# A change to a kernel

A Trainium2 kernel in Tile for eight cores. Each change is traced through the code before it is run; then its result is given, and at the end why.

## The inputs

From the reference program:

~~~python
kernel_name = 'mk_pixart_resid_d1_seqx_r8_8ba66b'
~~~

The reference program's inputs, by name, type and shape, before any split over the cores:

~~~text
x: bfloat16 [128, 64, 128]
cond_1024: bfloat16 [128, 128]
ctx_1024: bfloat16 [128, 64, 128]
L0_xcond_attn1_wq: bfloat16 [128, 1024]
L0_xcond_attn1_wk: bfloat16 [128, 1024]
L0_xcond_attn1_wv: bfloat16 [128, 1024]
L0_xcond_attn1_wo: bfloat16 [1024, 128]
L0_xcond_attn1_bo: bfloat16 [128]
L0_xcond_attn2_wq: bfloat16 [128, 1024]
L0_xcond_attn2_wk: bfloat16 [128, 1024]
L0_xcond_attn2_wv: bfloat16 [128, 1024]
L0_xcond_attn2_wo: bfloat16 [1024, 128]
L0_xcond_attn2_bo: bfloat16 [128]
L0_xcond_ff_w1: bfloat16 [128, 1024]
L0_xcond_ff_b1: bfloat16 [1024]
L0_xcond_ff_w2: bfloat16 [512, 128]
L0_xcond_ff_b2: bfloat16 [128]
L0_xcond_norm1_w: bfloat16 [128, 256]
L0_xcond_norm1_b: bfloat16 [256]
L0_xcond_norm2_w: bfloat16 [128, 256]
L0_xcond_norm2_b: bfloat16 [256]
L0_xcond_norm3_w: bfloat16 [128, 256]
L0_xcond_norm3_b: bfloat16 [256]
L0_ffn_wqkv: bfloat16 [24, 128]
L0_ffn_w1: bfloat16 [8, 704, 128]
L0_ffn_w2: bfloat16 [8, 128, 352]
~~~

## The kernel

This version passes the check below. Lines that stand in the diff are not repeated here, as marked.

~~~python
import numpy as np
import concourse.bass as bass
import concourse.tile as tile
from concourse import mybir
from concourse.kernels.custom_comms import mesh
dt = mybir.dt
A = mybir.AluOpType
AF = mybir.ActivationFunctionType
AX = mybir.AxisListType
F32, F32R, F16, BF16, U32 = dt.float32, dt.float32r, dt.float16, dt.bfloat16, dt.uint32
NG, NE, NF = 4, 8, 352
EPS = 1e-5
FO = (0, 128, 224)
def input_shard_spec():
    s = (("core_a", "core_b", "hbm"), None, None)
    return {"x": s, "ctx_1024": s, "cond_1024": s[:2]}
def kernel(tc, ins, outs):
    nc = tc.nc
    out = outs[0]
    W = {k[len("L0_xcond_"):]: v for k, v in ins.items() if k.startswith("L0_xcond_")}
    x, cond, ctx = ins["x"], ins["cond_1024"], ins["ctx_1024"]
    xf = x[:, :, :].rearrange("b s d -> (b s) d")
    cf = ctx[:, :, :].rearrange("b s d -> (b s) d")
    import contextlib
    st = contextlib.ExitStack()
    with st:
        cp = st.enter_context(tc.tile_pool(name="const", bufs=1))
        gp = st.enter_context(tc.tile_pool(name="grp", bufs=2))
        sp = st.enter_context(tc.tile_pool(name="small", bufs=3))
        pp = st.enter_context(tc.tile_pool(name="ps", bufs=8, space=bass.MemoryType.PSUM))
        def psum(name="ps", dtype=F32, n=512):
# ... lines 32 to 39 stand in the diff
        condT = const([128, 16], BF16, "condT")
        nc.scalar.dma_start_transpose(out=condT[:], in_=cond[:, :])
        def wload(name, eng, shape=None, ap=None):
            t = const(shape or [128, 1024], BF16, name)
            eng.dma_start(out=t[:], in_=ap if ap is not None else W[name][:, :])
            return t
        nw, nb, wts, rows = {}, {}, {}, {}
        def load_norm(i, eng):
            nw[i] = wload(f"norm{i}_w", eng, [128, 256])
            nb[i] = wload(f"norm{i}_b", eng, [128, 2], W[f"norm{i}_b"][:].rearrange("(h p) -> p h", p=128))
        def load_row(nm, eng):
            rows[nm] = const([128, 128], BF16, "r" + nm)
            eng.dma_start(out=rows[nm][:], in_=W[nm][:].partition_broadcast(128))
        load_norm(1, nc.scalar)
        wvr = gp.tile([128, 2, 1024], BF16, name="wvr", tag="P")
        def load_attn(i, what):
            for c in what:
                if c == "v":
                    nc.sync.dma_start(out=wvr[:, i - 1], in_=W[f"attn{i}_wv"][:, :])
                elif c == "o":
                    wts["o", i] = wload(f"attn{i}_wo", nc.sync, [128, 8, 128], W[f"attn{i}_wo"][:, :].rearrange("(hp p) d -> p hp d", p=128))
                else:
                    wts[c, i] = wload(f"attn{i}_w{c}", nc.sync)
        load_attn(1, "k")
        load_attn(1, "q")
        load_attn(1, "v")
        nc.scalar.dma_start(out=x0[:, 2:], in_=xr[:, 2:])
        load_row("attn1_bo", nc.sync)
        load_attn(1, "o")
        ctxT = const([128, 1024], BF16, "ctxT")
        KB = [const([128, 2, 8, 2, 64, 4], BF16, "KB0")]
        VB = [const([128, 2, 2, 4, 2, 64, 4], BF16, "VB0")]
        K2B = [KB[0][:, i].bitcast(F16) for i in range(2)]
        V2B = [VB[0][:, i].bitcast(F16) for i in range(2)]
        flat = lambda t: t[:].rearrange("p a b c k d -> p (a b c k d)").bitcast(F32)
# ... lines 75 to 85 stand in the diff
            for h in range(2):
                nc.tensor.matmul(ps[:, h * 16:h * 16 + 16], lhsT=nw[i][:, h * 128:h * 128 + 128], rhs=condT[:], start=True, stop=True)
            e = const([128, 2, 16], F32, f"emb{i}")
            b1 = const([128, 2], F32, f"embb{i}")
            nc.gpsimd.tensor_copy(b1[:], nb[i][:])
            nc.gpsimd.tensor_scalar(b1[:, 0:1], b1[:, 0:1], 1.0, None, A.add)
# ... lines 92 to 112 stand in the diff
            ps = psum("nT")
            for i, n in enumerate(tiles):
                nc.tensor.transpose(ps[:, i * 128:(i + 1) * 128], n[:], ident[:])
            return ps
        def adaln(g, which, ps):
            e = emb[which]
            sc = e[:, 0, g * 4:g * 4 + 4]
            sh = e[:, 1, g * 4:g * 4 + 4]
            v = lambda ap: ap.rearrange("p (b q) -> p b q", b=4)
            t1 = sp.tile([128, 256], F32, name="t1", tag="t1", bufs=2)
# ... lines 123 to 132 stand in the diff
        def two(ap):
            return ap.rearrange("p (c q) -> p c q", c=2)
        wvp = {}
        def permute_wv(i, eng):
            wvp[i] = const([128, 2, 2, 64, 4], BF16, f"wvp{i}")
            wr = wvr[:, i - 1].rearrange("d (b a h x) -> d h b x a", b=2, a=4, h=2)
            for h2 in range(2):
                for hb in range(2):
                    eng.tensor_copy(wvp[i][:, h2, hb], wr[:, h2, hb])
        def wv_half(i, h2):
            return wvp[i][:, h2].rearrange("d b x a -> d (b x a)")
        def kperm(ap):
            return ap.rearrange("p c k b -> p c b k")
        def stat(ap):
            return ap.rearrange("p s k -> p (s k)")
        def residual_bias(g, row, extra=None):
            r = sp.tile([128, 2, 128], F32, name="resb", tag="resb", bufs=3)
            for i in range(2):
                t = g * 2 + i
                nc.gpsimd.tensor_tensor(r[:, i, :], xl[:, t, :], rows[row][:], A.add)
                if extra is not None:
                    nc.gpsimd.tensor_tensor(r[:, i, :], r[:, i, :], extra[:, t, :], A.add)
            return r
        st8 = {}
        late = []
        def flush():
            while late:
# ... lines 160 to 270 stand in the diff
            b = slice(j * 64, j * 64 + 64)
            for hp in range(8):
                o = s[:, hp * 64:(hp + 1) * 64]
                if which == 1:
# ... lines 275 to 281 stand in the diff
            o = psum("o")
            for hp in range(8):
                rhs = P[:, j, hp * 64:(hp + 1) * 64]
                dst = o[:, hp * 64:(hp + 1) * 64]
                if which == 1:
                    for hl in range(2):
                        nc.tensor.matmul(dst, lhsT=stat(vb[:, hl, j % 2, j // 2 * 2 + hp // 4, :, :, hp % 4]), rhs=rhs, start=(hl == 0), stop=(hl == 1))
# ... lines 289 to 296 stand in the diff
            for j in range(4):
                s = score(which, g, j)
                nc.scalar.activation(e[:, j, :], s[:], AF.Exp, scale=0.125)
                if j:
                    zmm(j - 1)
                yield
            zmm(3)
            zs = sp.tile([8, 512], F32, name="zs", tag="zs", bufs=1)
# ... lines 305 to 314 stand in the diff
            OT = gp.tile([128, 2, 8, 256], BF16, name="OT", tag="OT")
            def norm(j):
                rb = psum("rb")
                nc.tensor.matmul(rb[:], lhsT=selb[:, j, :], rhs=r[:], start=True, stop=True)
                nc.vector.tensor_tensor(P[:, j, :], e[:, j, :].bitcast(F32), rb[:], A.mult)
            def value(j):
                o = pv(which, g, j, P)
                ov = o[:].rearrange("p (h q) -> p h q", h=8)
                split(OT[:, 0, :, j * 64:j * 64 + 64], OT[:, 1, :, j * 64:j * 64 + 64], ov)
            def proj(i):
                ps = psum("y")
                w = wts["o", which]
                for hp in range(8):
                    for hl in range(2):
                        nc.tensor.matmul(ps[:, :128], lhsT=OT[:, hl, hp, i * 128:(i + 1) * 128], rhs=w[:, hp, :],
                                         start=(hp == 0 and hl == 0), stop=(hp == 7 and hl == 1))
                nc.vector.tensor_tensor(xl[:, g * 2 + i, :], ps[:, :128], st8["res", which, g][:, i, :], A.add)
            norm(0)
            norm(1)
            yield
            value(0)
            norm(2)
            yield
            value(1)
            norm(3)
            yield
            value(2)
            proj(0)
            yield
            value(3)
            yield
            proj(1)
        def ffn(g):
            t0 = g * 2
            hT, res = st8["hT", 3, g], st8["res", 3, g]
            Fh = gp.tile([128, 2, 4, 256], BF16, name="Fh", tag="P")
            for c in range(4):
# ... lines 352 to 403 stand in the diff
            nc.vector.tensor_reduce(zz[:, :, :8], tn[:], AX.X, A.add)
            nc.vector.tensor_reduce(zz[:, :, 8:], dn[:], AX.X, A.add)
            nc.vector.reciprocal(zz[:, :, :8], zz[:, :, :8])
            lg = sp.tile([128, 2, 8], F32, name="lg", tag="lg", bufs=2)
            nc.vector.tensor_tensor(lg[:], zz[:, :, :8], zz[:, :, 8:], A.mult)
            m8 = sp.tile([128, 2, 8], F32, name="m8", tag="m8", bufs=2)
            i8 = sp.tile([128, 2, 8], U32, name="i8", tag="i8", bufs=2)
# ... lines 411 to 416 stand in the diff
            nc.gpsimd.tensor_tensor(sc[:, :, 0], m8[:, :, 0], m8[:, :, 1], A.subtract)
# ... lines 418 to 461 stand in the diff
        def send(g):
            a = allf[:, g]
            mesh.tile_mesh_allgather_device(tc, a, fin[:, 2 * g:2 * g + 2].rearrange("p t d -> p (t d)"), "R p f -> S p R f",
                                            replica_groups=[list(range(8))])
            for i in range(2):
                eng = nc.sync if i else nc.scalar
                eng.dma_start(out=of[:, :, 2 * g + i], in_=a[:, :, i * 128:(i + 1) * 128])
        def run(gen, n=10 ** 6):
# ... lines 470 to 569 stand in the diff
~~~

## The check

Each version is built for the chip and then run in the instruction-level simulator with its race detector on. The run must end, and the outputs must be finite and agree with the reference within bounds. A version can fail by a data race, a semaphore race, a deadlock, NaN or inf, wrong values, a read of memory that it has not written, or a refusal by the build. The simulator fills memory that was never written with NaN and refuses most reads of bytes that still belong to an earlier tile. Tile gives a tile its slot at its first write; tiles of one tag take their slots in the order in which the code first writes them, while other ready work may be reordered; a deadlock over slots is found when the kernel is built.

## Change 1, to the kernel above

~~~diff
--- before.py
+++ after.py
@@ -32,8 +32,6 @@
             return pp.tile([128, n], dtype, name=name, tag="ps")
         def const(shape, dtype, name):
             return cp.tile(shape, dtype, name=name)
-        def pe_sem():
-            pass
         x0 = const([128, 8, 128], BF16, "x0")
         xr = xf.rearrange("(t p) d -> p t d", p=128)
         nc.sync.dma_start(out=x0[:, :2], in_=xr[:, :2])
@@ -75,11 +73,12 @@
         flat7 = lambda t: t[:].rearrange("p a b c d k e -> p (a b c d k e)").bitcast(F32)
         mhalf = const([128, 4], F32, "mhalf")
         nc.gpsimd.memset(mhalf[:], -0.5)
-        io = sp.tile([128, 128], dt.int32, name="io", tag="nrm")
+        io = sp.tile([128, 128], dt.int32, name="io", tag="ic", bufs=1)
         nc.gpsimd.iota(io[:], pattern=[[1, 128]], base=0, channel_multiplier=-1)
         ident = const([128, 128], F32, "ident")
         nc.vector.tensor_scalar(ident[:], io[:], 0, None, A.is_equal)
-        nc.vector.memset(flat(KB[0]), 0.0)
+        nc.vector.memset(flat(KB[0])[:, :2048], 0.0)
+        nc.gpsimd.memset(flat(KB[0])[:, 2048:], 0.0)
         emb = {}
         def make_emb(i):
             ps = psum()
@@ -92,21 +91,22 @@
             for h in range(2):
                 nc.vector.tensor_scalar(e[:, h, :], ps[:, h * 16:h * 16 + 16], b1[:, h:h + 1], None, A.add)
             emb[i] = e
-        make_emb(1)
         xl = const([128, 8, 128], F32, "xl")
-        def ln_stats(src, n):
-            mv = sp.tile([128, 2, 2], F32, name="mv", tag="mv")
-            for i in range(n):
+        def ln_stats(src, tag="mv"):
+            mv = sp.tile([128, 2, 2], F32, name="mv", tag=tag)
+            for i in range(2):
                 s6 = sp.tile([128, 6], F32, name="s6", tag="s6")
                 nc.vector.bn_stats(s6[:], src(i))
                 nc.vector.bn_aggr(mv[:, i, :], s6[:])
+            return mv
+        def power(mv, mul, add, name):
             ve = sp.tile([128, 2], F32, name="ve", tag="ve")
-            nc.gpsimd.tensor_scalar(ve[:], mv[:, :, 1], EPS, None, A.add)
-            rs = sp.tile([128, 2], F32, name="rs", tag="rs")
+            nc.gpsimd.tensor_scalar(ve[:], mv[:, :, 1], mul, add, A.mult, A.add)
+            rs = sp.tile([128, 2], F32, name=name, tag=name)
             nc.gpsimd.tensor_tensor(rs[:], ve[:], mhalf[:, :2], A.pow)
-            return mv, rs
+            return rs
         def normed(i, src, mv, rs, name):
-            n = sp.tile([128, 128], F32, name=name, tag="nrm")
+            n = sp.tile([128, 128], F32, name=name, tag="nrm", bufs=4)
             nc.vector.tensor_scalar(n[:], src, mv[:, i, 0:1], rs[:, i:i + 1], A.subtract, A.mult)
             return n
         def transpose2(tiles):
@@ -123,10 +123,11 @@
             nc.vector.tensor_tensor(v(t1[:]), v(ps[:, :256]), sc[:, :, None].to_broadcast([128, 4, 64]), A.mult)
             t2 = sp.tile([128, 256], F32, name="t2", tag="t2", bufs=2)
             nc.gpsimd.tensor_tensor(v(t2[:]), v(t1[:]), sh[:, :, None].to_broadcast([128, 4, 64]), A.add)
-            hT = gp.tile([128, 2, 256], BF16, name="hT", tag="hT", bufs=3)
+            hT = gp.tile([128, 2, 256], BF16, name="hT", tag="hT", bufs=4)
+            st8["hT", which, g] = hT
+            yield
             nc.scalar.copy(hT[:, 0, :], t2[:])
             nc.gpsimd.tensor_tensor(hT[:, 1, :], t2[:], hT[:, 0, :], A.subtract)
-            return hT
         def split(dst_hi, dst_lo, ps):
             nc.scalar.copy(dst_hi, ps)
             nc.vector.tensor_tensor(dst_lo, ps, dst_hi, A.subtract)
@@ -160,111 +161,89 @@
                 late.pop()()
         def ln1(g):
             t0 = g * 2
-            mv, rs = ln_stats(lambda i: x0[:, t0 + i, :], 2)
-            v2 = sp.tile([128, 2], F32, name="v2", tag="v2")
-            nc.gpsimd.tensor_tensor(v2[:], rs[:], rs[:], A.mult)
-            nc.gpsimd.tensor_tensor(v2[:], v2[:], mv[:, :, 1], A.mult)
-            nc.gpsimd.tensor_scalar(v2[:], v2[:], EPS, None, A.add)
-            r2 = sp.tile([128, 2], F32, name="r2", tag="r2")
-            nc.gpsimd.tensor_tensor(r2[:], v2[:], mhalf[:, :2], A.pow)
-            nc.gpsimd.tensor_tensor(r2[:], r2[:], rs[:], A.mult)
+            mv = ln_stats(lambda i: x0[:, t0 + i, :])
+            r2 = power(mv, 1.0 + EPS, EPS * EPS, "r2")
+            yield
             ns = [normed(i, x0[:, t0 + i, :], mv, r2, "n1") for i in range(2)]
-            hT = adaln(g, 1, transpose2(ns))
+            yield
+            yield from adaln(g, 1, transpose2(ns))
+            yield
+            rs = power(mv, 1.0, EPS, "rs")
             for i in range(2):
                 nc.gpsimd.tensor_scalar(xl[:, t0 + i, :], x0[:, t0 + i, :], mv[:, i, 0:1], rs[:, i:i + 1], A.subtract, A.mult)
-            st8["hT", 1, g] = hT
             st8["res", 1, g] = residual_bias(g, "attn1_bo")
         def lnx(which, row, extra=None):
             def f(g):
                 t0 = g * 2
-                mv, rs = ln_stats(lambda i: xl[:, t0 + i, :], 2)
+                mv = ln_stats(lambda i: xl[:, t0 + i, :])
+                rs = power(mv, 1.0, EPS, "rs")
+                yield
                 ns = [normed(i, xl[:, t0 + i, :], mv, rs, "n2") for i in range(2)]
-                st8["hT", which, g] = adaln(g, which, transpose2(ns))
+                yield
+                yield from adaln(g, which, transpose2(ns))
+                yield
                 st8["res", which, g] = residual_bias(g, row, extra)
             return f
-        def pre1(g):
-            hT = st8["hT", 1, g]
-            Q = gp.tile([128, 2, 8, 256], BF16, name="Q", tag="Q")
-            Ks = gp.tile([128, 2, 8, 64, 4], BF16, name="Ks", tag="Ks", bufs=1)
-            Vs = gp.tile([128, 2, 2, 2, 2, 256], BF16, name="Vs", tag="Vs", bufs=1)
-            kb, vb = KB[0], VB[0]
-            st8["qkv", 1, g] = (Q, kb, vb)
-            for dst, w in ((Ks, wts["k", 1]), (Q, wts["q", 1])):
+        def kq(which, g):
+            one = which == 1
+            dt_ = BF16 if one else F16
+            n = 2 if one else 1
+            Q = gp.tile([128, n, 8, 256], dt_, name="Q", tag="Q")
+            Ks = gp.tile([128, n, 8, 64, 4], dt_, name="Ks", tag="Ks", bufs=1)
+            kb, vb = (KB[0], VB[0]) if one else (K2B[g % 2], V2B[g % 2])
+            st8["qkv", which, g] = (Q, kb, vb)
+            for dst, w in ((Ks, wts["k", which]), (Q, wts["q", which])):
+                if dst is Q or one:
+                    hT = st8["hT", which, g]
+                    rhs = [hT[:, 0, :], hT[:, 1, :]]
+                else:
+                    rhs = [ctxT[:, g * 256:g * 256 + 256]]
                 for c in range(4):
                     ps = psum("qk")
                     for k in range(2):
                         hp = 2 * c + k
-                        for hl in range(2):
-                            nc.tensor.matmul(ps[:, k * 256:(k + 1) * 256], lhsT=w[:, hp * 128:(hp + 1) * 128], rhs=hT[:, hl, :],
-                                             start=(hl == 0), stop=(hl == 1))
-                    hi, lo = (dst[:, hl, 2 * c:2 * c + 2] for hl in range(2))
+                        for r, x_ in enumerate(rhs):
+                            nc.tensor.matmul(ps[:, k * 256:(k + 1) * 256], lhsT=w[:, hp * 128:(hp + 1) * 128], rhs=x_,
+                                             start=(r == 0), stop=(r == len(rhs) - 1))
+                    parts = [dst[:, hl, 2 * c:2 * c + 2] for hl in range(n)]
+                    src = two(ps[:])
                     if dst is Ks:
-                        split(kperm(hi), kperm(lo), ps[:].rearrange("p (c b k) -> p c b k", c=2, b=4))
+                        parts = [kperm(p) for p in parts]
+                        src = ps[:].rearrange("p (c b k) -> p c b k", c=2, b=4)
+                    if one:
+                        split(*parts, src)
                     else:
-                        split(hi, lo, two(ps[:]))
+                        nc.scalar.copy(parts[0], src)
                     if dst is Ks and c == 3:
-                        for hl in range(2):
+                        for hl in range(n):
                             for h2 in range(2):
                                 pr = slice(h2 * 64, h2 * 64 + 64)
-                                nc.sync.dma_start(out=kb[pr, hl, :, h2], in_=Ks[pr, hl])
+                                nc.sync.dma_start(out=kb[pr, hl, :, h2] if one else kb[pr, :, h2], in_=Ks[pr, hl])
                     yield
+        def vv(which, g):
+            one = which == 1
+            n = 2 if one else 1
+            Vs = gp.tile([128, n, 2, 2, 2, 256], BF16 if one else F16, name="Vs", tag="Vs", bufs=1)
+            vb = st8["qkv", which, g][2]
             for h2 in range(2):
                 for i in range(2):
                     ps = psum("v")
-                    for hl in range(2):
-                        nc.tensor.matmul(ps[:], lhsT=hT[:, hl, i * 128:(i + 1) * 128], rhs=wv_half(1, h2), start=(hl == 0), stop=(hl == 1))
-                    split(Vs[:, 0, h2, i], Vs[:, 1, h2, i], two(ps[:]))
+                    for hl in range(n):
+                        l = st8["hT", 1, g][:, hl, i * 128:(i + 1) * 128] if one else ctxT[:, g * 256 + i * 128:g * 256 + i * 128 + 128]
+                        nc.tensor.matmul(ps[:], lhsT=l, rhs=wv_half(which, h2), start=(hl == 0), stop=(hl == n - 1))
+                    if one:
+                        split(Vs[:, 0, h2, i], Vs[:, 1, h2, i], two(ps[:]))
+                    else:
+                        nc.vector.tensor_copy(Vs[:, 0, h2, i], two(ps[:]))
                     yield
             def place():
                 for j in range(2):
                     for h2 in range(2):
-                        for hl in range(2):
-                            nc.sync.dma_start(out=vb[h2 * 64:h2 * 64 + 64, hl, j, :, h2].rearrange("p c x a -> p c (x a)"),
+                        for hl in range(n):
+                            dst = vb[h2 * 64:h2 * 64 + 64, hl, j, :, h2] if one else vb[h2 * 64:h2 * 64 + 64, j, :, h2]
+                            nc.sync.dma_start(out=dst.rearrange("p c x a -> p c (x a)"),
                                               in_=Vs[j * 64:j * 64 + 64, hl, h2].rearrange("p i c x -> p (i c) x"))
             late.append(place)
-        def pre2(g):
-            Ks = gp.tile([128, 8, 64, 4], F16, name="K2s", tag="Ks", bufs=1)
-            Vs = gp.tile([128, 2, 2, 2, 256], F16, name="V2s", tag="Vs", bufs=1)
-            Q = gp.tile([128, 8, 256], F16, name="Q2", tag="Q")
-            kb, vb = K2B[g % 2], V2B[g % 2]
-            st8["qkv", 2, g] = (Q, kb, vb)
-            gs = slice(g * 256, g * 256 + 256)
-            for c in range(4):
-                ps = psum("k2")
-                for k in range(2):
-                    hp = 2 * c + k
-                    nc.tensor.matmul(ps[:, k * 256:(k + 1) * 256], lhsT=wts["k", 2][:, hp * 128:(hp + 1) * 128], rhs=ctxT[:, gs], start=True, stop=True)
-                nc.scalar.copy(kperm(Ks[:, 2 * c:2 * c + 2]), ps[:].rearrange("p (c b k) -> p c b k", c=2, b=4))
-                if c == 3:
-                    for h2 in range(2):
-                        pr = slice(h2 * 64, h2 * 64 + 64)
-                        nc.sync.dma_start(out=kb[pr, :, h2], in_=Ks[pr])
-                yield
-            for h2 in range(2):
-                for i in range(2):
-                    ps = psum("v2")
-                    nc.tensor.matmul(ps[:], lhsT=ctxT[:, g * 256 + i * 128:g * 256 + i * 128 + 128], rhs=wv_half(2, h2), start=True, stop=True)
-                    nc.vector.tensor_copy(Vs[:, h2, i], two(ps[:]))
-                    yield
-            def place():
-                for j in range(2):
-                    for h2 in range(2):
-                        nc.sync.dma_start(out=vb[h2 * 64:h2 * 64 + 64, j, :, h2].rearrange("p c x a -> p c (x a)"),
-                                          in_=Vs[j * 64:j * 64 + 64, h2].rearrange("p i c x -> p (i c) x"))
-            if g == 0:
-                late.append(place)
-            else:
-                place()
-            hT = st8["hT", 2, g]
-            for c in range(4):
-                ps = psum("q2")
-                for k in range(2):
-                    hp = 2 * c + k
-                    for hl in range(2):
-                        nc.tensor.matmul(ps[:, k * 256:(k + 1) * 256], lhsT=wts["q", 2][:, hp * 128:(hp + 1) * 128], rhs=hT[:, hl, :],
-                                         start=(hl == 0), stop=(hl == 1))
-                nc.scalar.copy(Q[:, 2 * c:2 * c + 2, :], two(ps[:]))
-                yield
         def score(which, g, j):
             Q, kb, vb = st8["qkv", which, g]
             s = psum("s")
@@ -275,7 +254,7 @@
                     for n, (a, c) in enumerate(((0, 0), (0, 1), (1, 0))):
                         nc.tensor.matmul(o, lhsT=stat(kb[:, a, hp, :, :, j]), rhs=Q[:, c, hp, b], start=(n == 0), stop=(n == 2))
                 else:
-                    nc.tensor.matmul(o, lhsT=stat(kb[:, hp, :, :, j]), rhs=Q[:, hp, b], start=True, stop=True)
+                    nc.tensor.matmul(o, lhsT=stat(kb[:, hp, :, :, j]), rhs=Q[:, 0, hp, b], start=True, stop=True)
             return s
         def pv(which, g, j, P):
             Q, kb, vb = st8["qkv", which, g]
@@ -289,8 +268,9 @@
                 else:
                     nc.tensor.matmul(dst, lhsT=stat(vb[:, j % 2, j // 2 * 2 + hp // 4, :, :, hp % 4]), rhs=rhs, start=True, stop=True)
             return o
-        def main(which, g):
+        def scores(which, g, idx):
             e = gp.tile([128, 4, 512], F32R, name="e", tag="e")
+            st8["e", which, g] = e
             zps = psum("z")
             def zmm(j):
                 nc.tensor.matmul(zps[:], lhsT=selz[:, j, :], rhs=e[:, j, :], start=(j == 0), stop=(j == 3))
@@ -305,10 +285,14 @@
             nc.scalar.copy(zs[:], zps[:8, :])
             zr = sp.tile([128, 32], F32, name="zr", tag="zr", bufs=2)
             nc.sync.dma_start(out=zr[:], in_=zs[:].rearrange("r (c x) -> r c x", c=16))
+            st8["zr", which, g] = zr
+            yield
+        def values(which, g, idx):
+            e = st8["e", which, g]
             zi = sp.tile([128, 32], F32R, name="zi", tag="zi", bufs=2)
             with nc.allow_low_precision("rounded to the 12-bit matmul operand"):
-                nc.vector.reciprocal(zi[:], zr[:])
-            r = rz[g % 2]
+                nc.vector.reciprocal(zi[:], st8["zr", which, g][:])
+            r = rz[idx % 2]
             nc.sync.dma_start(out=r[:8, :].bitcast(F32).rearrange("r (c x) -> r c x", c=16), in_=zi[:].bitcast(F32))
             yield
             P = gp.tile([128, 4, 512], F16, name="P", tag="P")
@@ -352,52 +336,57 @@
                 ps = psum("u")
                 for k in (1, 0):
                     for hl in range(2):
-                        nc.tensor.matmul(ps[:, k * 256:(k + 1) * 256], lhsT=ffw1[:, (k * 4 + c) * 128:(k * 4 + c + 1) * 128], rhs=hT[:, hl, :],
+                        nc.tensor.matmul(ps[:, k * 256:(k + 1) * 256], lhsT=wts["ff1"][:, (k * 4 + c) * 128:(k * 4 + c + 1) * 128], rhs=hT[:, hl, :],
                                          start=(hl == 0), stop=(hl == 1))
                 gl = sp.tile([128, 256], F32, name="gl", tag="gl", bufs=2)
-                nc.scalar.activation(gl[:], ps[:, 256:], AF.Gelu, bias=fb[:, 4 + c:5 + c])
+                nc.scalar.activation(gl[:], ps[:, 256:], AF.Gelu, bias=wts["fb"][:, 4 + c:5 + c])
                 f32 = sp.tile([128, 256], F32, name="f32", tag="f32", bufs=2)
-                nc.vector.scalar_tensor_tensor(f32[:], ps[:, :256], fb[:, c:c + 1], gl[:], A.add, A.mult)
+                nc.vector.scalar_tensor_tensor(f32[:], ps[:, :256], wts["fb"][:, c:c + 1], gl[:], A.add, A.mult)
+                yield
                 nc.scalar.copy(Fh[:, 0, c, :], f32[:])
-                nc.gpsimd.tensor_tensor(Fh[:, 1, c, :], f32[:], Fh[:, 0, c, :], A.subtract)
-                yield
+                eng = nc.gpsimd if c % 2 else nc.vector
+                eng.tensor_tensor(Fh[:, 1, c, :], f32[:], Fh[:, 0, c, :], A.subtract)
+            yield
             for i in range(2):
                 ps = psum("y")
                 for c in range(4):
                     for hl in range(2):
-                        nc.tensor.matmul(ps[:, :128], lhsT=Fh[:, hl, c, i * 128:(i + 1) * 128], rhs=ffw2[:, c, :],
+                        nc.tensor.matmul(ps[:, :128], lhsT=Fh[:, hl, c, i * 128:(i + 1) * 128], rhs=wts["ff2"][:, c, :],
                                          start=(c == 0 and hl == 0), stop=(c == 3 and hl == 1))
                 nc.vector.tensor_tensor(xl[:, t0 + i, :], ps[:, :128], res[:, i, :], A.add)
-                yield
+            yield
         hN = const([128, 2, 1024], BF16, "hN")
-        sw = const([128, 8, 8], F32, "sw")
+        sw = const([128, 8, 8], F16, "sw")
         def gate(g):
             t0 = g * 2
-            mv, rs = ln_stats(lambda i: xl[:, t0 + i, :], 2)
+            mv = ln_stats(lambda i: xl[:, t0 + i, :])
+            rs = power(mv, 1.0, EPS, "rs")
+            yield
             ns = [normed(i, xl[:, t0 + i, :], mv, rs, "n4") for i in range(2)]
             gs = slice(g * 256, g * 256 + 256)
             ps = transpose2(ns)
             split(hN[:, 0, gs], hN[:, 1, gs], ps[:, :256])
+            yield
             mp = psum("m")
             for i in range(2):
                 for hl in range(2):
-                    nc.tensor.matmul(mp[:, i * 32:i * 32 + 32], lhsT=hN[:, hl, g * 256 + i * 128:g * 256 + i * 128 + 128], rhs=wg[:],
+                    nc.tensor.matmul(mp[:, i * 32:i * 32 + 32], lhsT=hN[:, hl, g * 256 + i * 128:g * 256 + i * 128 + 128], rhs=wts["wg"][:],
                                      start=(hl == 0), stop=(hl == 1))
-            yield
             m = sp.tile([128, 2, 32], F32, name="m", tag="m", bufs=2)
             nc.vector.tensor_copy(m[:], mp[:, :64].rearrange("p (i c) -> p i c", i=2))
             B4 = [128, 2, 8, 8]
             t4 = lambda nm: sp.tile(B4, F32, name=nm, tag="g" + nm, bufs=1)
             pr, tn, dn = t4("pr"), t4("tn"), t4("dn")
-            nc.gpsimd.tensor_tensor(pr[:], m[:, :, 0:8][:, :, :, None].to_broadcast(B4), m[:, :, 8:16][:, :, None, :].to_broadcast(B4), A.mult)
+            nc.vector.tensor_tensor(pr[:], m[:, :, 0:8][:, :, :, None].to_broadcast(B4), m[:, :, 8:16][:, :, None, :].to_broadcast(B4), A.mult)
             mx = sp.tile([128, 2, 8], F32, name="mx", tag="mx", bufs=2)
             nc.vector.tensor_reduce(mx[:], pr[:], AX.X, A.max)
-            nc.gpsimd.tensor_tensor(pr[:], pr[:], mx[:, :, :, None].to_broadcast(B4), A.subtract)
+            nc.vector.tensor_tensor(pr[:], pr[:], mx[:, :, :, None].to_broadcast(B4), A.subtract)
+            yield
             nc.scalar.activation(tn[:], pr[:], AF.Tanh, scale=0.5)
             nc.gpsimd.tensor_scalar(dn[:], tn[:], -1.0, 1.0, A.mult, A.add)
+            yield
             nc.vector.reciprocal(dn[:], dn[:])
-            nc.gpsimd.tensor_scalar(tn[:], tn[:], 1.0, None, A.add)
-            nc.gpsimd.tensor_tensor(tn[:], tn[:], dn[:], A.mult)
+            nc.vector.scalar_tensor_tensor(tn[:], tn[:], 1.0, dn[:], A.add, A.mult)
             nc.gpsimd.tensor_tensor(dn[:], tn[:], m[:, :, 24:32][:, :, None, :].to_broadcast(B4), A.mult)
             yield
             zz = sp.tile([128, 2, 16], F32, name="zz", tag="zz", bufs=2)
@@ -411,6 +400,7 @@
             for i in range(2):
                 nc.vector.max(m8[:, i], lg[:, i])
                 nc.vector.max_index(i8[:, i], m8[:, i], lg[:, i])
+            yield
             i8f = sp.tile([128, 2, 2], F32, name="i8f", tag="i8f", bufs=2)
             nc.gpsimd.tensor_copy(i8f[:], i8[:, :, :2])
             sc = sp.tile([128, 2, 2], F32, name="sc", tag="sc", bufs=2)
@@ -418,44 +408,54 @@
             nc.scalar.activation(sc[:, :, 1], sc[:, :, 0], AF.Tanh, scale=0.5)
             nc.gpsimd.tensor_scalar(sc[:, :, 0], sc[:, :, 1], 0.5, 0.5, A.mult, A.add)
             nc.gpsimd.tensor_scalar(sc[:, :, 1], sc[:, :, 1], -0.5, 0.5, A.mult, A.add)
+            yield
             s1 = sp.tile([128, 2, 2, 8], F32, name="s1", tag="s1", bufs=2)
             for i in range(2):
                 for k in range(2):
                     nc.vector.tensor_scalar(s1[:, i, k, :], icf[:, :8], i8f[:, i, k:k + 1], sc[:, i, k:k + 1], A.is_equal, A.mult)
-            nc.gpsimd.tensor_tensor(sw[:, t0:t0 + 2, :], s1[:, :, 0, :], s1[:, :, 1, :], A.add)
-            yield
+            nc.vector.tensor_tensor(sw[:, t0:t0 + 2, :], s1[:, :, 0, :], s1[:, :, 1, :], A.add)
+            yield
+            hs = gp.tile([128, 8, 256], BF16, name="hs", tag=("Q", "Q", "OT", "OT")[g])
+            st8["hs", g] = hs
+            for e in range(0, NE, 2):
+                ps = psum("sb")
+                for k in range(2):
+                    for i in range(2):
+                        nc.tensor.matmul(ps[:, k * 256 + i * 128:k * 256 + i * 128 + 128],
+                                         lhsT=sw[:, t0 + i, e + k:e + k + 1].to_broadcast([128, 128]), rhs=identb[:], start=True, stop=True)
+                sb = sp.tile([128, 512], F16, name="sb", tag="sb", bufs=2)
+                nc.scalar.copy(sb[:], ps[:])
+                nc.gpsimd.tensor_tensor(hs[:, e:e + 2, :], two(sb[:]), hN[:, 0, gs][:, None, :].to_broadcast([128, 2, 256]), A.mult)
+                yield
         fin = const([128, 8, 128], BF16, "fin")
         def moe(g):
             gs = slice(g * 256, g * 256 + 256)
+            hs = st8["hs", g]
+            py = [psum("ye") for i in range(2)]
             def down(e, Hs):
-                py = psum("ye")
                 for i in range(2):
-                    t = g * 2 + i
                     for c in range(3):
-                        nc.tensor.matmul(py[:, i * 128:(i + 1) * 128], lhsT=Hs[:, c, i * 128:(i + 1) * 128], rhs=w2T[:, c, e * 128:(e + 1) * 128],
-                                         start=(c == 0), stop=(c == 2))
-                    dst = fin if e == NE - 1 else xl
-                    nc.vector.scalar_tensor_tensor(dst[:, t, :], py[:, i * 128:(i + 1) * 128], sw[:, t, e:e + 1], xl[:, t, :], A.mult, A.add)
+                        nc.tensor.matmul(py[i][:, :128], lhsT=Hs[:, c, i * 128:(i + 1) * 128], rhs=wts["w2"][:, c, e * 128:(e + 1) * 128],
+                                         start=(e == 0 and c == 0), stop=(e == NE - 1 and c == 2))
             prev = None
             for e in range(NE):
-                base = e * 704
-                Hs = gp.tile([128, 3, 256], BF16, name="Hs", tag="Hs")
-                for c0, cn in ((0, 2), (2, 1)):
-                    pa, pg = psum("a"), psum("g")
-                    for half, ps in ((0, pa), (1, pg)):
-                        for c in range(cn):
-                            o = base + half * 352 + FO[c0 + c]
-                            nc.tensor.matmul(ps[:, c * 256:(c + 1) * 256], lhsT=w1T[:, o:o + 128], rhs=hN[:, 0, gs], start=True, stop=True)
-                    sa = sp.tile([128, 512], BF16, name="sa", tag="sa")
-                    n = cn * 256
-                    nc.scalar.activation(sa[:, :n], pa[:, :n], AF.Silu)
-                    nc.vector.tensor_tensor(Hs[:, c0:c0 + cn, :], pg[:, :n].rearrange("p (c q) -> p c q", c=cn),
-                                            sa[:, :n].rearrange("p (c q) -> p c q", c=cn), A.mult)
+                Hs = gp.tile([128, 3, 256], BF16, name="Hs", tag="Hs", bufs=3)
+                for c in range(3):
+                    ps = psum("ag")
+                    for half, x_ in ((0, hN[:, 0, gs]), (1, hs[:, e, :])):
+                        o = e * 704 + half * 352 + FO[c]
+                        nc.tensor.matmul(ps[:, half * 256:(half + 1) * 256], lhsT=wts["w1"][:, o:o + 128], rhs=x_, start=True, stop=True)
+                    sa = sp.tile([128, 256], BF16, name="sa", tag="sa")
+                    nc.scalar.activation(sa[:], ps[:, :256], AF.Silu)
+                    nc.vector.tensor_tensor(Hs[:, c, :], ps[:, 256:], sa[:], A.mult)
                 if prev:
                     down(*prev)
                 prev = (e, Hs)
                 yield
             down(*prev)
+            for i in range(2):
+                t = g * 2 + i
+                nc.vector.tensor_tensor(fin[:, t, :], py[i][:, :128], xl[:, t, :], A.add)
             yield
         of = out[:, :, :].rearrange("b s d -> (b s) d").rearrange("(r t p) d -> p r t d", r=8, t=8, p=128)
         allf = KB[0][:].rearrange("p a b c k d -> p (a b c k d)").rearrange("p (g r f) -> p g r f", g=4, r=8)
@@ -470,100 +470,143 @@
             for _ in range(n):
                 if next(gen, "end") == "end":
                     return
-        ln1(0)
-        permute_wv(1, nc.gpsimd)
-        nc.gpsimd.memset(flat7(VB[0]), 0.0)
-        ip = const([128, 1], dt.int32, "ip")
-        nc.gpsimd.iota(ip[:], pattern=[[0, 1]], base=0, channel_multiplier=1)
-        ic = sp.tile([128, 128], dt.int32, name="ic", tag="nrm")
-        nc.gpsimd.iota(ic[:], pattern=[[1, 128]], base=0, channel_multiplier=0)
-        ipf = const([128, 1], F32, "ipf")
-        nc.vector.tensor_copy(ipf[:], ip[:])
-        icf = const([128, 128], F32, "icf")
-        nc.vector.tensor_copy(icf[:], ic[:])
-        ph = const([128, 1], F32, "ph")
-        nc.vector.tensor_scalar(ph[:], ipf[:], 64.0, None, A.is_ge)
-        ch = sp.tile([128, 128], F32, name="ch", tag="nrm")
-        nc.vector.tensor_scalar(ch[:], icf[:], 64.0, None, A.is_ge)
-        selz = const([128, 4, 128], F32R, "selz")
-        selb = const([128, 4, 128], F32R, "selb")
-        for j in range(4):
-            pj = const([128, 1], F32, f"pj{j}")
-            nc.vector.tensor_scalar(pj[:], ph[:], float(2 * j), None, A.add)
-            nc.vector.tensor_scalar(selz[:, j, :], icf[:], pj[:, 0:1], None, A.is_equal)
-            cj = sp.tile([128, 128], F32, name=f"cj{j}", tag="cj", bufs=1)
-            nc.vector.tensor_scalar(cj[:], ch[:], float(2 * j), None, A.add)
-            nc.vector.tensor_scalar(selb[:, j, :], cj[:], ipf[:, 0:1], None, A.is_equal)
-        rz = []
-        for i in range(2):
-            t = const([128, 512], F32R, f"rz{i}")
-            nc.vector.tensor_scalar(t[:].rearrange("p (a b) -> p a b", a=4), icf[:, None, :].to_broadcast([128, 4, 128]), 0.0, None, A.mult)
-            rz.append(t)
-        run(pre1(0))
-        flush()
-        ln1(1)
-        def loads2():
-            nc.sync.dma_start_transpose(out=ctxT[:], in_=cf)
-            load_norm(2, nc.sync)
-            load_row("attn2_bo", nc.sync)
-            for c in "kvqo":
-                load_attn(2, c)
-            make_emb(2)
-            permute_wv(2, nc.gpsimd)
-        def loads3():
-            load_norm(3, nc.sync)
-            load_row("ff_b2", nc.sync)
-            make_emb(3)
-        loads2()
-        jobs = [(main, 1, g) for g in range(4)] + [(main, 2, g) for g in range(4)]
-        lns = [ln1] * 4 + [lnx(2, "attn2_bo")] * 4 + [lnx(3, "ff_b2", x0)] * 4
-        for i, (fn, which, g) in enumerate(jobs):
-            if i == 1:
-                loads3()
-                ffw1 = wload("ff_w1", nc.sync)
+        ET = mybir.EngineType
+        with tc.manual_schedule(engines={ET.Pool, ET.DVE, ET.SP}):
+            l0, l1 = ln1(0), ln1(1)
+            run(l0, 1)
+            make_emb(1)
+            run(l0, 3)
+            run(l1, 1)
+            run(l0, 1)
+            permute_wv(1, nc.gpsimd)
+            k0 = kq(1, 0)
+            run(k0, 2)
+            run(l1, 1)
+            run(k0, 2)
+            run(l1, 1)
+            run(k0, 1)
+            run(l1, 2)
+            run(k0)
+            nc.gpsimd.memset(flat7(VB[0]), 0.0)
+            ip = const([128, 1], dt.int32, "ip")
+            nc.gpsimd.iota(ip[:], pattern=[[0, 1]], base=0, channel_multiplier=1)
+            ic = sp.tile([128, 128], dt.int32, name="ic", tag="ic", bufs=1)
+            nc.gpsimd.iota(ic[:], pattern=[[1, 128]], base=0, channel_multiplier=0)
+            ipf = const([128, 1], F32, "ipf")
+            nc.gpsimd.tensor_copy(ipf[:], ip[:])
+            icf = const([128, 128], F32, "icf")
+            nc.gpsimd.tensor_copy(icf[:], ic[:])
+            ph = const([128, 1], F32, "ph")
+            nc.vector.tensor_scalar(ph[:], ipf[:], 64.0, None, A.is_ge)
+            ch = sp.tile([128, 128], F32, name="ch", tag="ch", bufs=1)
+            nc.vector.tensor_scalar(ch[:], icf[:], 64.0, None, A.is_ge)
+            selz = const([128, 4, 128], F32R, "selz")
+            selb = const([128, 4, 128], F32R, "selb")
+            for j in range(4):
+                pj = const([128, 1], F32, f"pj{j}")
+                nc.vector.tensor_scalar(pj[:], ph[:], float(2 * j), None, A.add)
+                nc.vector.tensor_scalar(selz[:, j, :], icf[:], pj[:, 0:1], None, A.is_equal)
+                cj = sp.tile([128, 128], F32, name=f"cj{j}", tag="cj", bufs=1)
+                nc.vector.tensor_scalar(cj[:], ch[:], float(2 * j), None, A.add)
+                nc.vector.tensor_scalar(selb[:, j, :], cj[:], ipf[:, 0:1], None, A.is_equal)
+            identb = const([128, 128], F16, "identb")
+            nc.gpsimd.tensor_copy(identb[:], ident[:])
+            rz = []
+            for i in range(2):
+                t = const([128, 512], F32R, f"rz{i}")
+                nc.vector.tensor_scalar(t[:].rearrange("p (a b) -> p a b", a=4), icf[:, None, :].to_broadcast([128, 4, 128]), 0.0, None, A.mult)
+                rz.append(t)
+        def loads(i):
+            if i == 0:
+                nc.sync.dma_start_transpose(out=ctxT[:], in_=cf)
+                load_norm(2, nc.sync)
+                load_row("attn2_bo", nc.sync)
+                for c in "kvqo":
+                    load_attn(2, c)
+                make_emb(2)
+                permute_wv(2, nc.gpsimd)
+            elif i == 1:
+                load_norm(3, nc.sync)
+                load_row("ff_b2", nc.sync)
+                make_emb(3)
+                wts["ff1"] = wload("ff_w1", nc.sync)
                 ffb1 = wload("ff_b1", nc.sync, [128, 8], W["ff_b1"][:].rearrange("(c p) -> p c", p=128))
-                ffw2 = wload("ff_w2", nc.sync, [128, 4, 128], W["ff_w2"][:, :].rearrange("(c p) d -> p c d", p=128))
-                fb = const([128, 8], F32, "fb")
-                nc.gpsimd.tensor_copy(fb[:], ffb1[:])
-            if i == 2:
-                wg = const([128, 32], BF16, "wg")
+                wts["ff2"] = wload("ff_w2", nc.sync, [128, 4, 128], W["ff_w2"][:, :].rearrange("(c p) d -> p c d", p=128))
+                wts["fb"] = const([128, 8], F32, "fb")
+                nc.gpsimd.tensor_copy(wts["fb"][:], ffb1[:])
+            elif i == 2:
+                wg = wts["wg"] = const([128, 32], BF16, "wg")
                 for r in (0, 8):
                     nc.sync.dma_start_transpose(out=wg[:, 2 * r:2 * r + 16], in_=ins["L0_ffn_wqkv"][r:r + 16, :])
-                w1T = const([128, NE * 704], BF16, "w1T")
+                w1T = wts["w1"] = const([128, NE * 704], BF16, "w1T")
                 w1f = ins["L0_ffn_w1"][:, :, :].rearrange("e f d -> (e f) d")
                 for q in range(4):
                     nc.sync.dma_start_transpose(out=w1T[:, q * 1408:(q + 1) * 1408], in_=w1f[q * 1408:(q + 1) * 1408, :])
-                w2T = const([128, 3, NE * 128], BF16, "w2T")
+            elif i == 3:
+                w2T = wts["w2"] = const([128, 3, NE * 128], BF16, "w2T")
                 w2f = ins["L0_ffn_w2"][:, :, :].rearrange("e d f -> (e d) f")
                 for c in range(3):
                     nc.sync.dma_start_transpose(out=w2T[:, c, :], in_=w2f[:, FO[c]:FO[c] + 128])
                 nc.gpsimd.memset(w2T[:32, 2, :], 0.0)
-            m = fn(which, g)
-            nxt = i + 1
-            p = pre1(nxt) if nxt < 4 else pre2(nxt - 4) if nxt < 8 else iter(())
-            run(m, 5)
-            run(p, 7)
-            if i + 2 < 12:
-                lns[i + 2]((i + 2) % 4)
+        jobs = [(1, g) for g in range(4)] + [(2, g) for g in range(4)]
+        lns = [ln1] * 4 + [lnx(2, "attn2_bo")] * 4 + [lnx(3, "ff_b2", x0)] * 4
+        nil = lambda: iter(())
+        old = nil()
+        for i in range(9):
+            S = scores(*jobs[i], i) if i < 8 else nil()
+            V = vv(*jobs[i]) if i < 8 else nil()
+            K = kq(*jobs[i + 1]) if i < 7 else nil()
+            L = lns[i + 2]((i + 2) % 4) if i + 2 < 12 else nil()
+            if i:
+                run(old, 1)
+            run(S, 1)
+            run(L, 1)
+            run(K, 1)
+            run(S, 1)
+            run(K, 1)
+            run(S, 1)
+            run(L, 1)
+            run(K, 1)
+            run(S, 2)
+            run(K, 1)
+            run(old, 1)
+            run(V, 1)
+            run(L, 1)
             for _ in range(5):
-                run(m, 1)
-                run(p, 1)
-            run(m)
-            run(p)
+                run(old, 1)
+                run(K, 1)
+                run(V, 1)
+                run(L, 1)
+            run(old)
+            run(K)
+            run(V)
+            run(L)
             flush()
+            loads(i)
+            if i < 8:
+                old = values(*jobs[i], i)
         gates = [gate(g) for g in range(4)]
+        L = lns[11](3)
+        F = [ffn(g) for g in range(4)]
+        run(F[0], 5)
+        run(L, 2)
         for g in range(4):
-            f = ffn(g)
-            run(f, 4)
-            if g < 2:
-                lns[8 + g + 2](g + 2)
-            run(f)
-            if g:
-                run(gates[g - 1])
-        mo = moe(0)
-        run(mo, 1)
-        run(gates[3])
+            nx = F[g + 1] if g < 3 else nil()
+            run(nx, 2)
+            run(F[g])
+            run(L, 2)
+            G = gates[g]
+            for _ in range(3):
+                run(G, 1)
+                run(nx, 1)
+            if g < 3:
+                run(G)
+        mo = None
         for g in range(4):
+            mo = moe(g)
+            if g == 0:
+                for _ in range(8):
+                    run(mo, 1)
+                    run(gates[3], 2)
             run(mo)
             send(g)
-            mo = moe(g + 1) if g < 3 else None
~~~

### Trace

1. The hunks, in order.
 - `pe_sem` is removed.
 - `io` moves to tag "ic" with one buffer. The KB[0] memset is split between DVE and Pool.
 - `ln_stats` is split into `ln_stats` and `power`. "nrm" gets 4 buffers and hT gets 4. `adaln` becomes a generator.
 - `ln1` and `lnx` become five-step generators.
 - `pre1`/`pre2` become `kq` and `vv`. `main` becomes `scores` and `values`.
 - `ffn` yields in other places, and `gate` builds `hs` through a matmul of `sw`, now F16.
 - `moe` accumulates all experts in two PSUM tiles.
 - The driver is rewritten, with a `manual_schedule` block for the setup.

2. KB[0] holds 2·8·2·64·4 = 8192 bf16, so the F32 view has 4096 columns. The memsets cover 0..2047 and 2048..4095. The zero blocks are complete.

3. Is the closed form of `r2` right? The old form was ((v/(v+E))+E)^-½ · (v+E)^-½ = (v+E(v+E))^-½. The new form is `power(mv, 1.0 + EPS, EPS * EPS)`, giving v(1+E)+E². They are equal.

4. Setup order. `l0` runs 1, then `make_emb(1)`, then 3 steps (normed; transpose with t1 and t2; hT copy), then its last step. `l1` gets 1+1+1+2 = 5 steps. `emb[1]` exists before `adaln` reads it at step 3, and hT is written at step 4, before `k0` reads it. `flat7(VB[0])` is zeroed after K and Q but before any `place`. `io` and `ic` share one slot; the only reader of `io` is the `ident` compare, traced earlier. `ch` and `cj` have one buffer each, and their readers follow their writers on DVE. In this block no tile needs a slot whose last reader is traced later: two hT, two resb, two mv, four nrm.

5. Does K of the next job overwrite KB[0] while `scores` still reads it? The Ks DMA is issued in `K` step 4. The driver runs S1, K1, S1, K1, S1, K1, `run(S, 2)`, then K1. All four scores are traced before the fourth K step, so the DMA takes a WAR dependency after the reads. At i=3, `kq(2,0)` writes K2B[0], a view of the same tile, also after the four scores. At i=4 it writes the other half.

6. VB: `vv(i)` appends `place`, and `flush()` comes after `run(old)`. `old` at iteration i is job i-1, the last reader of the previous V. `values(i)` runs at i+1, after the flush. For i=0 the memset is already traced. Vs has one buffer and is flushed before the next `vv`. The which-2 destination `vb[..., j, :, h2]` has shape [64,4,64,4] and the source p (i c) x is [64,4,256], so the shapes match.

7. Availability under name. `kq` of job i+1 needs hT(i+1). For job 1 that comes from `l1`; for later jobs it comes from `L` of iteration i-1. `lnx(2)` for g=0 runs at i=2 and reads xl group 0, written by `values(1,0)` at i=1. `lnx(3)` for g=0 runs at i=6, after `values(2,0)` at i=5. `L` at i=8 is lns[10], and lns[11] comes after the loop, when `values(2,3)` is done. The k and q weights for attention 2 are loaded at i=0 and first used at i=3.

8. Do the residual tiles exceed their 3 buffers? In iteration 1 they are res 0 (read by `old`), 1, 2 and the new 3: four. `L` takes its fifth step in the second trip of the inner loop, while `proj(1)` of `old` comes in the fifth trip (steps 3, 4, 5, 6, 7). So the first write of res 3, on Pool, waits for a read traced later. Does that read depend on it? `values` uses PE, ACT, DVE and SP: `norm`, `split`, the projections and a reciprocal. None reads res 3 or a later Pool result, and nothing in `old` waits for the fifth step of `L`. The write waits, DVE finishes `proj(1)`, and the slot frees. There is no cycle. This part lies outside the manual block.

9. Other slots. At iteration i, at most hT i, i+1 and i+2 are live: three of four. For e, i-1 and i: two of two. e(i+1) is first written after `old` i-1 is traced. zr has the same two. P: one plus wvr until `permute_wv(2)`. rz alternates by `idx`: written at step 1 of `values`, read by its four norms. PSUM: z plus short-lived tiles, in first-write order; the readers of the short-lived ones do not wait for later tiles.

10. FFN tail. `F[0]` runs 5 steps. Each next one gets 2+3 = 5 and is then finished. Fh of g+2 starts after F[g] is done, with two buffers. `L` gets 2+2+1 steps, so hT and res(3,3) exist before `F[3]` starts at g=2. f32 and gl have two buffers with one outstanding per generator.

11. `gate`: pr, tn and dn have one buffer each. Gates 0..2 finish before the next starts. Gate 3 takes 3 steps, then up to 16 within `moe(0)`. It needs 8 yields, 4 more in the `hs` loop and the end, 13 in all, so hs(3) is written before `moe(3)`. The left-out lines in the middle carry no printed change. `hs` is 4096 bytes in slots of 8192; tags Q and OT are free by then.

12. The broadcast matmul: lhsT is sw[k] repeated over 128 columns and rhs is the identity, so out[m,n] = sw[n]. Both operands are F16. Pool reads `sb` from SBUF, not PSUM. The gate half is then scaled by sw, and silu(a)·(sw·g) equals sw times the old product by linearity. Rounding to F16 and bf16 adds about one bf16 rounding, of the kind Hs already has.

13. PSUM in `moe`: py[0] and py[1] are separate tiles, hence separate banks. Each has one start (e=0, c=0) followed by 23 adding matmuls. The Trainium skill's PSUM page says `first_mm` clears the bits of the whole bank × quadrant; no other start falls into these banks. In the "ag" tile, two starts write disjoint halves, each complete in one matmul, so nothing is lost. `fin` takes py plus xl once.

14. Space: const about 97 KB decimal, gp about 82.4 KB, sp about 22 KB, together about 202,000 bytes. The SBUF page gives roughly 208 KiB usable, 212,992 bytes. The margin is about 11,000 bytes, so an overflow is not expected.

15. Weighing. The riskiest new access is the fourth residual tile in three slots. It closes because `proj(1)`, which reads `st8["res", which, g]`, depends on nothing on Pool behind it. The KB overwrite is closed by `run(S, 2)` ahead of the fourth K step. What remains is the unseen behaviour of `manual_schedule` and the tolerance for the rounded gate weights. The forecast is a pass.

Verdict before the run: it passes the check (chance of passing: 80 in 100).

### Result

The version passed the check.

## Why change 1 passed

A near version deadlocked:

~~~text
concourse.bass_interp.DeadlockException: Deadlock detected!
Tile Fh_3171 (needed by I-3181, InstTensorCopy from kernel.py::346) is waiting for a slot of tag 'P' of pool 'grp' (bufs=2); all of that tag's slots are held by hs_2971, hs_3138.
Tile f32_3232 (needed by I-3233, InstTensorScalarPtr from kernel.py::344) is waiting for a slot of tag 'f32' (without tag= or offset=, a tile's tag is its name) of pool 'small' (bufs=2); all of that tag's slots are held by f32_3179, f32_3190.
[cut]
~~~

From that version to this one:

~~~diff
--- before.py
+++ after.py
@@ -416,5 +416,5 @@
             nc.vector.tensor_tensor(sw[:, t0:t0 + 2, :], s1[:, :, 0, :], s1[:, :, 1, :], A.add)
             yield
-            hs = gp.tile([128, 8, 256], BF16, name="hs", tag="P")
+            hs = gp.tile([128, 8, 256], BF16, name="hs", tag=("Q", "Q", "OT", "OT")[g])
             st8["hs", g] = hs
             for e in range(0, NE, 2):
~~~

The place most easily broken is the lifetime of `hs`. Each gate writes one and only `moe(g)` reads it. `hs(0)`, `hs(1)` and `hs(2)` are all written before any `moe` is traced. `tag=("Q", "Q", "OT", "OT")[g]` puts two in each of two tags with two slots, whose attention tiles have had their last reads traced. In this phase tag "P" then serves only `Fh`, at most two alive.

In the near version `tag="P"` put `hs` beside `Fh`. By the printed driver order, `hs(0)` and `hs(1)` are first written before `F[3]` writes its `Fh`, so both slots wait for `moe(0)` or `moe(1)`, traced after the whole FFN loop. The message says this: `Fh_3171` waits while `hs_2971` and `hs_3138` hold all of 'P'. `Fh_3171` is likely that of `F[3]`.

The second line follows: `f32_3232` waits on `f32_3179` and `f32_3190`, whose readers are likely the stalled `Fh` writes. The rest of the cycle is cut from the message; likely the MoE work queues behind these tiles. The rule, slots given at first write in code order, comes from the checker's stated rules and the message. The build stopped, so nothing reached a chip.

The trace in hindsight. The forecast was right, but the decisive lifetime was barely tested. Step 11 says "tags Q and OT are free by then" without counting that the four `hs` fill two slots of each tag and are released only in `moe`. Step 15 ranks the fourth residual tile as riskiest; its count of four against three buffers is correct, and the pass settles that doubt.

Step 14 is false at "sp about 22 KB". The printed `sp` tiles, with small ones padded to 32 bytes, add up to 24,672 bytes, so the margin is about 9,000 bytes, not "about 11,000 bytes". It still fits, as the build confirms.

Step 9's claim that PSUM readers "do not wait for later tiles" was asserted rather than traced. `manual_schedule` and the rounding tolerance, left open in step 15, are settled for the checker.

To carry over. When a change adds a tile written in one phase and read only in a later one, count how many are alive together per tag. Check that no tile first written in between, here `Fh`, needs a slot of that tag while such tiles hold them all.
